# A change to a kernel

A Trainium2 kernel in Tile for eight cores. Each change is traced through the code before it is run; then its result is given, and at the end why.

## The inputs

From the reference program:

~~~python
kernel_name = 'mk_adaln_d1_jaxref_r8_479349'
_drawn_inputs = setup_float32
def setup_float32(seed: int=0):
    np.random.seed(seed)
    _w = jnp.asarray
    def _L0_attn_setup():
        import jax, jax.numpy as jnp
        import numpy as np
        B, S, H = (4, 256, 256)
        key = jax.random.key(0)
        k1, k2, k3 = jax.random.split(key, 3)
        xav_qkv = float(np.sqrt(6.0 / (H + 3 * H)))
        xav_out = float(np.sqrt(6.0 / (H + H)))
        return {'hidden_states': jax.random.normal(k1, (B, S, H), dtype=jnp.float32), 'w_qkv': jax.random.uniform(k2, (3 * H, H), minval=-xav_qkv, maxval=xav_qkv, dtype=jnp.float32), 'b_qkv': jnp.zeros((3 * H,), dtype=jnp.float32), 'w_out': jax.random.uniform(k3, (H, H), minval=-xav_out, maxval=xav_out, dtype=jnp.float32), 'b_out': jnp.zeros((H,), dtype=jnp.float32)}
    _L0_attn_in = _L0_attn_setup()
    def _L0_ffn_setup():
        import jax, jax.numpy as jnp
        import numpy as np
        GROUP_SIZE = 64
        def ternary_quant(w_fp32, g=GROUP_SIZE):
            w = w_fp32.astype(jnp.bfloat16)
            w_g = w.reshape(-1, g)
            scale = jnp.clip(jnp.mean(jnp.abs(w_g), axis=-1, keepdims=True), 1e-08, None)
            q = jnp.clip(jnp.round(w_g / scale), -1, 1)
            w_hat = (q * scale).reshape(w.shape)
            return w + jax.lax.stop_gradient(w_hat - w)
        def rms_norm(x):
            eps = jnp.finfo(x.dtype).eps.astype(jnp.float32)
            xf = x.astype(jnp.float32)
            inv = jax.lax.rsqrt(jnp.mean(xf * xf, axis=-1, keepdims=True) + eps)
            return (xf * inv).astype(x.dtype)
        key = jax.random.key(0)
        k1, k2, k3 = jax.random.split(key, 3)
        B, S, D = (2, 256, 256)
        H = 4 * D
        x = jax.random.normal(k1, (B, S, D), dtype=jnp.float32).astype(jnp.bfloat16)
        w_gate_up = jax.random.normal(k2, (2 * H, D), dtype=jnp.float32) * 0.02
        w_proj = jax.random.normal(k3, (D, H), dtype=jnp.float32) * 0.02
        return {'x': x, 'w_gate_up': w_gate_up, 'w_proj': w_proj}
    _L0_ffn_in = _L0_ffn_setup()
    _L0_c = _w((lambda *s: np.random.randn(*s).astype(np.float32) * 0.05)(2, 256))
    _L0_wmod = _w((lambda *s: np.random.randn(*s).astype(np.float32) * 0.05)(256, 6 * 256) * 256 ** (-0.5))
    _d = {'L0_attn_hidden_states': _L0_attn_in['hidden_states'], 'L0_attn_w_qkv': _L0_attn_in['w_qkv'], 'L0_attn_b_qkv': _L0_attn_in['b_qkv'], 'L0_attn_w_out': _L0_attn_in['w_out'], 'L0_attn_b_out': _L0_attn_in['b_out'], 'L0_ffn_w_gate_up': _L0_ffn_in['w_gate_up'], 'L0_ffn_w_proj': _L0_ffn_in['w_proj'], 'L0_c': _L0_c, 'L0_wmod': _L0_wmod}
    _x0 = _d['L0_attn_hidden_states']
    _d['L0_attn_hidden_states'] = jax.random.normal(jax.random.fold_in(jax.random.key(0), 1), (2, 512, 256), dtype=_x0.dtype)
    del _x0
    return _d
def setup_float32(seed=0):
    import zlib
    import numpy as np
    out = dict(_drawn_inputs(seed))
    spreads = {'L0_attn_b_qkv': (0.0, 0.333), 'L0_attn_b_out': (0.0, 0.338)}
    factors = {}
    for name, (base, spread) in spreads.items():
        noise = np.random.default_rng([zlib.crc32(name.encode()), seed]).standard_normal(out[name].shape)
        drawn = base * np.exp(spread * noise) if base else spread * noise
        out[name] = jnp.asarray(drawn.astype(out[name].dtype))
    for name, factor in factors.items():
        out[name] = (out[name] * factor).astype(out[name].dtype)
    return out
def setup_inputs():
    return {k: jnp.asarray(v).astype(jnp.bfloat16) for k, v in setup_float32(0).items()}
~~~

## The kernel

This version passes the check below.

~~~python
from contextlib import ExitStack
import concourse.bass as bass
from concourse import mybir
from concourse.libnrt import PhysicalAddress, get_dma_mask_from_physical, logical_to_physical_core_id
from concourse.masks import make_identity
BF = mybir.dt.bfloat16
F32 = mybir.dt.float32
I16 = mybir.dt.int16
ALU = mybir.AluOpType
AF = mybir.ActivationFunctionType
X = mybir.AxisListType.X
E = mybir.EngineType
def input_shard_spec():
    return {
        "L0_attn_hidden_states": ("core_a", None, None),
        "L0_c": ("core_a", None),
        "L0_ffn_w_gate_up": (("core_a", "core_b", "hbm"), None),
        "L0_ffn_w_proj": (None, ("core_a", "core_b", "hbm")),
    }
def kernel(tc, ins, outs):
    nc = tc.nc
    x, c = ins["L0_attn_hidden_states"], ins["L0_c"]
    wqkv, bqkv = ins["L0_attn_w_qkv"], ins["L0_attn_b_qkv"]
    wout, bout = ins["L0_attn_w_out"], ins["L0_attn_b_out"]
    wgu, wpj, wmod = ins["L0_ffn_w_gate_up"], ins["L0_ffn_w_proj"], ins["L0_wmod"]
    out = outs[0]
    T, V_, S_, G_, Y_ = nc.tensor, nc.vector, nc.scalar, nc.gpsimd, nc.sync
    with (
        tc.sbuf_pool(name="sb", bufs=1) as sb,
        tc.psum_pool(name="ps", bufs=1) as pp,
        ExitStack() as gather,
    ):
        def bank(b, dt=F32):
            return pp.tile([128, 512 if dt == F32 else 1024], dt, name="b%d" % b, tag="b%d" % b)
        def t(shape, dt, name):
            return sb.tile(shape, dt, name=name)
        x_all = t([128, 4, 256], BF, "x_all")
        wn = t([128, 768], BF, "wn")
        cT = t([128, 2], BF, "cT")
        wm = [t([128, 2, w], BF, "wm%d" % i) for i, w in enumerate((512, 256, 768))]
        wq = t([128, 6, 256], BF, "wq")
        wo = t([128, 2, 256], BF, "wo")
        brow = t([8, 128], BF, "brow")
        bq = t([128, 8], BF, "bq")
        ident = t([128, 128], BF, "ident")
        ones = t([128, 128], BF, "ones")
        epst = t([128, 2], F32, "epst")
        c0011 = t([128, 6], F32, "c0011")
        dmy = t([128, 512], BF, "dmy")
        dps = [bank(7)]
        def warm(n, w=512):
            for _ in range(n):
                T.matmul(dps[0][:, 0:w], lhsT=dmy[:, 0:128], rhs=dmy[:, 0:w], start=True, stop=True)
        yn = t([128, 3, 256], BF, "yn")
        yf = t([128, 4, 256], BF, "yf")
        wmr = wmod[:, :].rearrange("(k p) n -> p k n", p=128)
        wqr = wqkv[:, :].rearrange("(j p) d -> p j d", p=128)
        xr = x[0, :, :].rearrange("(p t) d -> p t d", p=128)
        with tc.manual_schedule(engines={E.PE, E.DVE, E.Activation, E.Pool, E.SP}):
            Y_.dma_start(out=x_all[:, 0:2, :], in_=xr[:, 0:2, :])
            S_.dma_start(out=x_all[:, 2:4, :], in_=xr[:, 2:4, :])
            Y_.dma_start(out=cT[:], in_=c[0, :].rearrange("(k p) -> p k", p=128))
            S_.dma_start(out=wq[:, 0:4, :], in_=wqr[:, 0:4, :])
            Y_.dma_start(out=wm[0][:], in_=wmr[:, :, 0:512])
            Y_.dma_start(out=wo[:], in_=wout[:, :].rearrange("(j p) d -> p j d", p=128))
            Y_.dma_start(out=wq[:, 4:6, :], in_=wqr[:, 4:6, :])
            Y_.dma_start(out=wm[1][:], in_=wmr[:, :, 512:768])
            Y_.dma_start(out=wn[:, 0:512].rearrange("p (a d) -> p a d", a=2), in_=wgu[:, :].rearrange("(a p) d -> p a d", p=128))
            Y_.dma_start(out=wn[:, 512:768].rearrange("p (a d) -> p a d", a=2), in_=wpj[:, :].rearrange("(a p) d -> p a d", p=128))
            Y_.dma_start(out=wm[2][:], in_=wmr[:, :, 768:1536])
            S_.preload_act_table_set("natural_log_exp_and_others")
            V_.memset(dmy[:], 0.0)
            V_.memset(ones[:], 1.0)
            V_.memset(yn[:], 0.0)
            V_.memset(c0011[:], 0.0)
            V_.memset(c0011[:, 2:4], 1.0)
            make_identity(nc, ident[:])
            G_.dma_start(out=brow[0:6, :], in_=bqkv[:].rearrange("(k p) -> k p", p=128))
            G_.dma_start(out=brow[6:8, :], in_=bout[:].rearrange("(k p) -> k p", p=128))
            G_.memset(epst[:, 0:1], 1e-5)
            G_.memset(epst[:, 1:2], 1.1920928955078125e-07)
            G_.memset(yf[:], 0.0)
            pid_pe = T.partition_id()
            warm(5)
            st = t([128, 4, 6], F32, "st")
            mv = t([128, 2, 2], F32, "mv")
            mv23 = [t([128, 2], F32, "mv%d" % i) for i in (2, 3)]
            rs = [t([128, w], F32, "rs%d" % i) for i, w in enumerate((2, 1, 1))]
            rl = t([128, 2], F32, "rl")
            rl23 = [t([128, 1], F32, "rl%d" % i) for i in (2, 3)]
            n1 = t([128, 4, 256], BF, "n1")
            ce = t([128, 2], F32, "ce")
            sc = t([128, 2], BF, "sc")
            V_.bn_stats(st[:, 0, :], x_all[:, 0, :])
            V_.bn_stats(st[:, 1, :], x_all[:, 1, :])
            V_.bn_aggr(mv[:, 0, :], st[:, 0, :])
            V_.bn_aggr(mv[:, 1, :], st[:, 1, :])
            S_.activation(ce[:], cT[:], AF.Exp, scale=-1.0)
            S_.activation(ce[:], ce[:], AF.Ln, bias=1.0)
            S_.activation(rl[:, 0:2], mv[:, 0:2, 1], AF.Ln, bias=epst[:, 0:1])
            S_.activation(ce[:], ce[:], AF.Exp, scale=-1.0)
            S_.activation(rs[0][:], rl[:, 0:2], AF.Exp, scale=-0.5)
            G_.tensor_tensor(sc[:], ce[:], cT[:], ALU.mult)
            V_.bn_stats(st[:, 2, :], x_all[:, 2, :])
            V_.bn_stats(st[:, 3, :], x_all[:, 3, :])
            V_.bn_aggr(mv23[0][:], st[:, 2, :])
            V_.bn_aggr(mv23[1][:], st[:, 3, :])
            for i in range(2):
                S_.activation(rl23[i][:], mv23[i][:, 1:2], AF.Ln, bias=epst[:, 0:1])
            for i in range(2):
                S_.activation(rs[1 + i][:], rl23[i][:], AF.Exp, scale=-0.5)
            upb = bank(1, BF)
            ap_ = bank(0)
            for m in range(2):
                for k in range(2):
                    T.matmul(ap_[:, m * 256:(m + 1) * 256], lhsT=wq[:, k, m * 128:(m + 1) * 128], rhs=wq[:, 2 + k, :], start=k == 0, stop=k == 1)
            As = t([128, 2, 256], BF, "As")
            S_.copy(As[:], ap_[:].rearrange("p (m d) -> p m d", m=2))
            tp, tpo = [bank(2, BF), bank(7, BF)], [bank(3, BF), bank(6, BF)]
            for i in range(4):
                V_.tensor_scalar(n1[:, i, :], x_all[:, i, :], mv[:, i, 0:1] if i < 2 else mv23[i - 2][:, 0:1], rs[0][:, i:i + 1] if i < 2 else rs[i - 1][:], ALU.subtract, ALU.mult)
            def ntr(i):
                for k in range(2):
                    T.transpose(tp[k][:, i * 128:(i + 1) * 128], n1[:, i, k * 128:(k + 1) * 128], ident[:])
            md = [t([128, 4], F32, "md0"), t([128, 6], F32, "md1")]
            gs = [t([128, 2], F32, "gs%d" % b) for b in range(2)]
            gm = [t([128, 2], F32, "gm%d" % b) for b in range(2)]
            gg = [t([128, 2], BF, "gg%d" % b) for b in range(2)]
            ugs = t([128, 2], F32, "ugs")
            def mod(dst, w, n):
                for j in range(n):
                    for k in range(2):
                        T.matmul(dst[:, j:j + 1], lhsT=w[:, k, j * 128:(j + 1) * 128], rhs=sc[:, k:k + 1], start=k == 0, stop=k == 1)
            def sh(b, k):
                return md[b][:, k:k + 1]
            def scl(b, k):
                return md[b][:, 2 + k:3 + k]
            def gate(b, raw):
                G_.tensor_scalar(gs[b][:], raw, 0.0, 0.5, ALU.is_ge, ALU.subtract)
                G_.tensor_tensor(gm[b][:], raw, gs[b][:], ALU.mult)
                G_.tensor_scalar(gm[b][:], gm[b][:], 0.125, 4.0, ALU.max, ALU.mult)
                G_.tensor_tensor(gg[b][:], gs[b][:], gm[b][:], ALU.mult)
            mp0 = bank(4)
            mod(mp0, wm[0], 4)
            ntr(0)
            wtp = bank(5, BF)
            for j in range(2):
                for k in range(2):
                    T.transpose(wtp[:, k * 256 + j * 128:k * 256 + (j + 1) * 128], wo[:, j, k * 128:(k + 1) * 128], ident[:])
            for k in range(2):
                T.transpose(tpo[k][:, 0:128], n1[:].rearrange("p t d -> p (t d)")[:, bass.ds((pid_pe % 4) * 256 + k * 128, 128)], ident[:])
            ntr(1)
            T.transpose(upb[:, 0:8], brow[:, :], ident[0:8, 0:8])
            ntr(2)
            ntr(3)
            V_.tensor_tensor(md[0][:], mp0[:, 0:4], c0011[:, 0:4], ALU.add)
            woT = t([128, 2, 256], BF, "woT")
            V_.tensor_copy(woT[:], wtp[:, 0:512].rearrange("p (k o) -> p k o", k=2))
            hq = [t([128, 128], BF, "hq%d" % k) for k in range(2)]
            hT = [t([128, 512], BF, "hT%d" % k) for k in range(2)]
            V_.tensor_scalar(hq[0][:], tpo[0][:, 0:128], scl(0, 0), sh(0, 0), ALU.mult, ALU.add)
            S_.activation(hq[1][:], tpo[1][:, 0:128], AF.Identity, scale=scl(0, 1), bias=sh(0, 1))
            V_.tensor_copy(bq[:], upb[:, 0:8])
            V_.tensor_scalar(hT[1][:], tp[1][:, 0:512], scl(0, 1), sh(0, 1), ALU.mult, ALU.add)
            S_.activation(hT[0][:], tp[0][:, 0:512], AF.Identity, scale=scl(0, 0), bias=sh(0, 0))
            bp_ = bank(5)
            def bmm(m):
                for k in range(2):
                    T.matmul(bp_[:, m * 256:(m + 1) * 256], lhsT=wq[:, 4 + k, m * 128:(m + 1) * 128], rhs=woT[:, k, :], start=k == 0, stop=k == 1)
            bmm(0)
            up_ = bank(1)
            qp = [bank(0), bank(3)]
            for m in range(2):
                for k in range(2):
                    T.matmul(qp[m][:, 0:128], lhsT=As[:, k, m * 128:(m + 1) * 128], rhs=hq[k][:], start=k == 0, stop=k == 1)
                if m == 0:
                    for m_ in range(2):
                        for k in range(2):
                            T.matmul(up_[:, m_:m_ + 1], lhsT=wq[:, 2 + k, m_ * 128:(m_ + 1) * 128], rhs=bq[:, k:k + 1], start=k == 0, stop=k == 1)
            bmm(1)
            ug = bank(4)
            mod(ug, wm[1], 2)
            V_.tensor_copy(ugs[:], up_[:, 0:2])
            qT = [t([128, 128], BF, "qT%d" % m) for m in range(2)]
            for m in range(2):
                V_.tensor_scalar(qT[m][:], qp[m][:, 0:128], ugs[:, m:m + 1], 0.0625, ALU.add, ALU.mult)
            Bs = t([128, 2, 256], BF, "Bs")
            for m in range(2):
                S_.copy(Bs[:, m, :], bp_[:, m * 256:(m + 1) * 256])
            V_.tensor_scalar(gs[0][:], ug[:, 0:2], 0.0, 0.5, ALU.is_ge, ALU.subtract)
            V_.tensor_tensor(gm[0][:], ug[:, 0:2], gs[0][:], ALU.mult)
            V_.tensor_scalar(gm[0][:], gm[0][:], 0.125, 4.0, ALU.max, ALU.mult)
            gsum = [t([128, 4], F32, "gsum%d" % i) for i in range(3)]
            gsc = [t([128, 4], F32, "gsc%d" % i) for i in range(3)]
            gri = [t([128, 4], F32, "gri%d" % i) for i in range(3)]
            qu = [t([128, 256], BF, "qu%d" % i) for i in range(3)]
            qr = [t([128, 256], BF, "qr%d" % i) for i in range(3)]
            wr = [t([128, 256], BF, "wr%d" % i) for i in range(3)]
            wsh = [t([128, 256], BF, "wsh%d" % i) for i in range(3)]
            def grp(z):
                return z.rearrange("p (g e) -> p g e", e=64)
            def gmean(e, i):
                e.tensor_reduce(gsum[i][:], grp(wn[:, i * 256:(i + 1) * 256]), X, ALU.add, apply_absolute_value=True)
            def ginv(i):
                V_.tensor_scalar(gsc[i][:], gsum[i][:], 1.0 / 64, 1e-8, ALU.mult, ALU.max)
                V_.reciprocal(gri[i][:], gsc[i][:])
            def gdiv(i):
                G_.tensor_tensor(grp(qu[i][:]), grp(wn[:, i * 256:(i + 1) * 256]), gri[i][:].broadcast_to([128, 4, 64]), ALU.mult)
            def ground(i):
                V_.tensor_scalar(qu[i][:], qu[i][:], -1.0, 1.0, ALU.max, ALU.min)
                V_.tensor_scalar(qr[i][:], qu[i][:], 12582912.0, 12582912.0, ALU.add, ALU.subtract)
            def gscale(i):
                G_.tensor_tensor(grp(wr[i][:]), grp(qr[i][:]), gsc[i][:].broadcast_to([128, 4, 64]), ALU.mult)
            gmean(V_, 0)
            V_.tensor_tensor(gg[0][:], gs[0][:], gm[0][:], ALU.mult)
            ginv(0)
            gdiv(0)
            gmean(V_, 1)
            ginv(1)
            sp_ = bank(6)
            T.matmul(sp_[:], lhsT=qT[0][:], rhs=hT[0][:], start=True, stop=False)
            T.matmul(sp_[:], lhsT=qT[1][:], rhs=hT[1][:], start=False, stop=True)
            bro = bank(0)
            for k in range(2):
                T.matmul(bro[0:1, 0:256], lhsT=bq[:, 4 + k:5 + k], rhs=woT[:, k, :], start=k == 0, stop=False)
            for k in range(2):
                T.matmul(bro[0:1, k * 128:(k + 1) * 128], lhsT=bq[:, 6 + k:7 + k], rhs=ident[:], start=False, stop=k == 1)
            brs = t([1, 256], BF, "brs")
            S_.copy(brs[:], bro[0:1, 0:256])
            nm = t([128, 1], F32, "nm")
            ground(0)
            V_.tensor_reduce(nm[:], sp_[:], X, ALU.max, negate=True)
            gscale(0)
            gdiv(1)
            vp = [bank(2), bank(7)]
            vs = [t([128, 2, 256], BF, "vs%d" % h) for h in range(2)]
            def vmm(i):
                z = vp[i // 2][:, (i % 2) * 256:(i % 2 + 1) * 256]
                for k in range(2):
                    T.matmul(z, lhsT=hT[k][:, i * 128:(i + 1) * 128], rhs=Bs[:, k, :], start=k == 0, stop=False)
                T.matmul(z, lhsT=ones[0:1, :], rhs=brs[:], start=False, stop=True)
            vmm(0)
            gap = bank(1)
            for k in range(2):
                T.matmul(gap[:, k * 128:(k + 1) * 128], lhsT=gg[0][:, k:k + 1].broadcast_to([128, 128]), rhs=ident[:], start=True, stop=True)
            vmm(1)
            GA = t([128, 256], F32, "GA")
            S_.copy(GA[:], gap[:, 0:256])
            mp1 = bank(5)
            mod(mp1, wm[2], 6)
            vmm(2)
            vmm(3)
            P = [t([128, 256], BF, "P%d" % h) for h in range(2)]
            PT = [t([128, 256], BF, "PT%d" % h) for h in range(2)]
            ptp = [bank(3, BF), bank(4, BF)]
            def ptr(h):
                for i in range(2):
                    T.transpose(ptp[h][:, i * 128:(i + 1) * 128], P[h][:, i * 128:(i + 1) * 128], ident[:])
            for h in range(2):
                S_.activation(P[h][:], sp_[:, h * 256:(h + 1) * 256], AF.Exp, bias=nm[:])
            for h in range(2):
                V_.tensor_tensor(vs[h][:], vp[h][:].rearrange("p (i d) -> p i d", i=2), GA[:].rearrange("p (i d) -> p i d", i=1).broadcast_to([128, 2, 256]), ALU.mult)
                if h == 0:
                    ground(1)
            gscale(1)
            wtq = bank(0, BF)
            def wtr(i):
                for k in range(2):
                    T.transpose(wtq[:, i * 256 + k * 128:i * 256 + (k + 1) * 128], wr[i][:, k * 128:(k + 1) * 128], ident[:])
            wtr(0)
            ptr(0)
            ptr(1)
            S_.copy(wsh[0][:], wtq[:, 0:256])
            S_.copy(PT[0][:], ptp[0][:, 0:256])
            V_.tensor_copy(PT[1][:], ptp[1][:, 0:256])
            wallg = [t([128, 8, 256], BF, "wallg%d" % a) for a in range(2)]
            wallp = t([128, 8, 256], BF, "wallp")
            cc = gather.enter_context(tc.collective(replica_groups=[list(range(8))], shared_outs=[wallg[0][:], wallg[1][:], wallp[:]], sems=3))
            def spread(i, dst):
                return cc.remote_dma_broadcast_einops(dst[:], wsh[i][:], remote_sem=cc.sems[i], repeat="R p f -> S p R f")
            incs = [spread(0, wallg[0])]
            xo = bank(1)
            T.matmul(xo[:, 0:256], lhsT=ident[:], rhs=x_all[:].rearrange("p t d -> p (t d)")[:, bass.ds((pid_pe % 4) * 256, 256)], start=True, stop=True)
            wtr(1)
            op_, rp = bank(6), bank(2)
            def pvm(i):
                T.matmul(op_[:, 0:256], lhsT=PT[i // 2][:, (i % 2) * 128:(i % 2 + 1) * 128], rhs=vs[i // 2][:, i % 2, :], start=i == 0, stop=i == 3)
            pvm(0)
            pvm(1)
            for i in range(4):
                T.matmul(rp[:, 0:1], lhsT=PT[i // 2][:, (i % 2) * 128:(i % 2 + 1) * 128], rhs=ones[:, 0:1], start=i == 0, stop=i == 3)
            pvm(2)
            pvm(3)
            rsum = t([128, 1], F32, "rsum")
            S_.copy(wsh[1][:], wtq[:, 256:512])
            incs.append(spread(1, wallg[1]))
            xb = t([128, 256], F32, "xb")
            S_.copy(xb[:], xo[:, 0:256])
            V_.tensor_tensor(md[1][:], mp1[:, 0:6], c0011[:], ALU.add)
            V_.reciprocal(rsum[:], rp[:, 0:1])
            gate(1, md[1][:, 4:6])
            dps[0] = bank(7)
            warm(5)
            gmean(V_, 2)
            ginv(2)
            x2 = t([128, 256], F32, "x2")
            V_.scalar_tensor_tensor(x2[:], op_[:, 0:256], rsum[:], xb[:], ALU.mult, ALU.add)
            gdiv(2)
            st2 = t([128, 6], F32, "st2")
            mv2 = t([128, 2], F32, "mv2")
            rs2 = t([128, 1], F32, "rs2")
            S_.preload_act_table_set("abs_reciprocal_sqrt_and_small")
            gbp = bank(3)
            for k in range(2):
                T.matmul(gbp[:, k * 128:(k + 1) * 128], lhsT=gg[1][:, k:k + 1].broadcast_to([128, 128]), rhs=ident[:], start=True, stop=True)
            GB = t([128, 256], F32, "GB")
            V_.bn_stats(st2[:], x2[:])
            V_.bn_aggr(mv2[:], st2[:])
            S_.activation(rs2[:], mv2[:, 1:2], AF.Abs_reciprocal_sqrt, bias=epst[:, 0:1])
            S_.copy(GB[:], gbp[:, 0:256])
            S_.preload_act_table_set("silu_and_others")
            n2 = [t([128, 128], BF, "n2%d" % k) for k in range(2)]
            ground(2)
            gscale(2)
            wtr(2)
            for k in range(2):
                V_.tensor_scalar(n2[k][:], x2[:, k * 128:(k + 1) * 128], mv2[:, 0:1], rs2[:], ALU.subtract, ALU.mult)
            V_.tensor_copy(wsh[2][:], wtq[:, 512:768])
            incs.append(spread(2, wallp))
            warm(3)
            t2 = [bank(2, BF), bank(4, BF)]
            for k in range(2):
                T.transpose(t2[k][:, 0:128], n2[k][:], ident[:])
            h2T = [t([128, 128], BF, "h2T%d" % k) for k in range(2)]
            for k in range(2):
                V_.tensor_scalar(h2T[k][:], t2[k][:, 0:128], scl(1, k), sh(1, k), ALU.mult, ALU.add)
            for i, w in enumerate((*wallg, wallp)):
                cc.wait_inc(cc.sems[i], incs[i], acquire=[w[:]])
            gather.close()
            hid = [t([128, 2, 128], BF, "hid%d" % q) for q in range(4)]
            sg = [t([128, 2, 128], F32, "sg%d" % q) for q in range(4)]
            def gmm(pt, base, q, i, k):
                T.matmul(pt[:, i * 128:(i + 1) * 128], lhsT=wallg[q // 2][:, base + 2 * (q % 2) + i, k * 128:(k + 1) * 128], rhs=h2T[k][:], start=k == 0, stop=k == 1)
            def gu(base, q, b):
                pt = bank(b)
                for i in range(2):
                    for k in range(2):
                        gmm(pt, base, q, i, k)
                return pt
            def pv(z):
                return z[:, 0:256].rearrange("p (j t) -> p j t", j=2)
            hsq = [t([128, 2, 128], BF, "hsq%d" % q) for q in range(4)]
            def mul(q, up):
                V_.tensor_tensor(hid[q][:], sg[q][:], pv(up), ALU.mult)
            def silu(q, gp):
                S_.activation(sg[q][:], pv(gp), AF.Silu)
            first = [(bank(b), base, q) for b, base, q in ((0, 0, 0), (1, 4, 0), (3, 0, 1), (5, 4, 1))]
            for pt, base, q in first:
                gmm(pt, base, q, 0, 0)
            for pt, base, q in first:
                gmm(pt, base, q, 0, 1)
                gmm(pt, base, q, 1, 0)
                gmm(pt, base, q, 1, 1)
                if base == 0:
                    silu(q, pt)
                else:
                    mul(q, pt)
            for q in (0, 1):
                V_.tensor_tensor(hsq[q][:], hid[q][:], hid[q][:], ALU.mult)
            g2, g3 = gu(0, 2, 6), gu(0, 3, 7)
            silu(2, g2)
            silu(3, g3)
            u2, u3 = gu(4, 2, 0), gu(4, 3, 1)
            V_.tensor_tensor(hid[2][:], sg[2][:], pv(u2), ALU.mult)
            V_.tensor_tensor(hid[3][:], sg[3][:], pv(u3), ALU.mult)
            for q in (2, 3):
                V_.tensor_tensor(hsq[q][:], hid[q][:], hid[q][:], ALU.mult)
            S_.preload_act_table_set("abs_reciprocal_sqrt_and_small")
            yy, ssp = bank(4), bank(2)
            def sumsq(q):
                for j in range(2):
                    T.matmul(ssp[:, 0:1], lhsT=hsq[q][:, j, :], rhs=ones[:, 0:1], start=q + j == 0, stop=q + j == 4)
            def ymm(q):
                for j in range(2):
                    T.matmul(yy[:, 0:256], lhsT=hid[q][:, j, :], rhs=wallp[:, 2 * (2 * (q % 2) + j) + q // 2, :], start=q + j == 0, stop=q + j == 4)
            ymm(0)
            ymm(1)
            ymm(2)
            sumsq(0)
            sumsq(1)
            ymm(3)
            sumsq(2)
            sumsq(3)
            rr = t([128, 1], F32, "rr")
            S_.activation(rr[:], ssp[:, 0:1], AF.Abs_reciprocal_sqrt, bias=epst[:, 1:2], scale=1.0 / 1024)
            yt = t([128, 256], F32, "yt")
            V_.tensor_tensor(yt[:], yy[:, 0:256], GB[:], ALU.mult)
            yo = t([128, 256], BF, "yo")
            V_.scalar_tensor_tensor(yo[:], yt[:], rr[:], x2[:], ALU.mult, ALU.add)
        outr = out[:, :, :].rearrange("b (p r) d -> b p r d", p=128)
        nc.sync.dma_start(out=outr[0][:, 0, :], in_=yo[:])
        with tc.collective(replica_groups=[list(range(8))], shared_outs=[yn[:], yf[:]], sems=2) as cc:
            sn, sf = cc.sems
            for arm in tc.SwitchCoreId([E.Pool], n=256):
                rank = arm.logical % 8
                phys = [logical_to_physical_core_id(arm.logical - rank + r, arm.node_id_4, trn_type="TRN2") for r in range(8)]
                masks = [get_dma_mask_from_physical(p, phys[0]) for p in phys]
                to = PhysicalAddress.from_phys(phys[0], node_id=arm.node_id_4)
                to = dict(pid=to.pnc, routing_id=to.rid, dma_engine_mask=masks[rank])
                if 0 < rank < 4:
                    cc.remote_dma(yn[:, rank - 1, :], yo[:], remote_sem=sn, **to)
                elif rank >= 4:
                    cc.remote_dma(yf[:, rank - 4, :], yo[:], remote_sem=sf, **to)
                if rank == 0:
                    cc.wait_entry_barrier(synchronizes=[yn[:], yf[:]])
                    cc.wait_inc(sn, sum(bin(m).count("1") for m in masks[1:4]), acquire=[yn[:]])
                    cc.wait_inc(sf, sum(bin(m).count("1") for m in masks[4:8]), acquire=[yf[:]])
        nc.sync.dma_start(out=outr[0][:, 1:4, :], in_=yn[:])
        nc.sync.dma_start(out=outr[1], in_=yf[:])
~~~

## The check

Each version is built for the chip and then run in the instruction-level simulator with its race detector on. The run must end, and the outputs must be finite and agree with the reference within bounds. A version can fail by a data race, a semaphore race, a deadlock, NaN or inf, wrong values, a read of memory that it has not written, or a refusal by the build. The simulator fills memory that was never written with NaN and refuses most reads of bytes that still belong to an earlier tile. Tile gives a tile its slot at its first write; tiles of one tag take their slots in the order in which the code first writes them, while other ready work may be reordered; a deadlock over slots is found when the kernel is built.

## Change 1, to the kernel above

~~~diff
--- before.py
+++ after.py
@@ -45,6 +45,7 @@
         ident = t([128, 128], BF, "ident")
         ones = t([128, 128], BF, "ones")
         epst = t([128, 2], F32, "epst")
+        hot = t([128, 2], BF, "hot")
         c0011 = t([128, 6], F32, "c0011")
         dmy = t([128, 512], BF, "dmy")
         dps = [bank(7)]
@@ -60,17 +61,20 @@
             Y_.dma_start(out=x_all[:, 0:2, :], in_=xr[:, 0:2, :])
             S_.dma_start(out=x_all[:, 2:4, :], in_=xr[:, 2:4, :])
             Y_.dma_start(out=cT[:], in_=c[0, :].rearrange("(k p) -> p k", p=128))
+            S_.dma_start(out=wn[:, 0:512].rearrange("p (a d) -> p a d", a=2), in_=wgu[:, :].rearrange("(a p) d -> p a d", p=128))
             S_.dma_start(out=wq[:, 0:4, :], in_=wqr[:, 0:4, :])
             Y_.dma_start(out=wm[0][:], in_=wmr[:, :, 0:512])
             Y_.dma_start(out=wo[:], in_=wout[:, :].rearrange("(j p) d -> p j d", p=128))
+            Y_.dma_start(out=wm[1][:], in_=wmr[:, :, 512:768])
             Y_.dma_start(out=wq[:, 4:6, :], in_=wqr[:, 4:6, :])
-            Y_.dma_start(out=wm[1][:], in_=wmr[:, :, 512:768])
-            Y_.dma_start(out=wn[:, 0:512].rearrange("p (a d) -> p a d", a=2), in_=wgu[:, :].rearrange("(a p) d -> p a d", p=128))
             Y_.dma_start(out=wn[:, 512:768].rearrange("p (a d) -> p a d", a=2), in_=wpj[:, :].rearrange("(a p) d -> p a d", p=128))
             Y_.dma_start(out=wm[2][:], in_=wmr[:, :, 768:1536])
             S_.preload_act_table_set("natural_log_exp_and_others")
             V_.memset(dmy[:], 0.0)
             V_.memset(ones[:], 1.0)
+            V_.memset(hot[:], 0.0)
+            V_.memset(hot[0:64, 0:1], 1.0)
+            V_.memset(hot[64:128, 1:2], 1.0)
             V_.memset(yn[:], 0.0)
             V_.memset(c0011[:], 0.0)
             V_.memset(c0011[:, 2:4], 1.0)
@@ -109,6 +113,13 @@
                 S_.activation(rl23[i][:], mv23[i][:, 1:2], AF.Ln, bias=epst[:, 0:1])
             for i in range(2):
                 S_.activation(rs[1 + i][:], rl23[i][:], AF.Exp, scale=-0.5)
+            gsc = [t([128, w], F32, "gsc%d" % i) for i, w in enumerate((8, 4))]
+            gri = [t([128, w], F32, "gri%d" % i) for i, w in enumerate((8, 4))]
+            absw = t([128, 512], BF, "absw")
+            tqg = bank(6, BF)
+            for j in range(4):
+                T.transpose(tqg[:, j * 128:(j + 1) * 128], wn[:, j * 128:(j + 1) * 128], ident[:])
+            S_.activation(absw[:], tqg[:, 0:512], AF.Abs)
             upb = bank(1, BF)
             ap_ = bank(0)
             for m in range(2):
@@ -140,116 +151,112 @@
                 G_.tensor_tensor(gm[b][:], raw, gs[b][:], ALU.mult)
                 G_.tensor_scalar(gm[b][:], gm[b][:], 0.125, 4.0, ALU.max, ALU.mult)
                 G_.tensor_tensor(gg[b][:], gs[b][:], gm[b][:], ALU.mult)
-            mp0 = bank(4)
+            msc = bank(4)
+            mp0, gps, ug, up_, wbv = (msc[:, 32 * i:32 * i + w] for i, w in enumerate((4, 8, 2, 2, 2)))
+            ntr(0)
+            ntr(1)
             mod(mp0, wm[0], 4)
-            ntr(0)
+            T.transpose(upb[:, 0:8], brow[:, :], ident[0:8, 0:8])
+            for j in range(4):
+                T.matmul(gps[:, 2 * j:2 * j + 2], lhsT=absw[:, j * 128:(j + 1) * 128], rhs=hot[:], start=True, stop=True)
             wtp = bank(5, BF)
+            for k in range(2):
+                T.transpose(tpo[k][:, 0:128], n1[:].rearrange("p t d -> p (t d)")[:, bass.ds((pid_pe % 4) * 256 + k * 128, 128)], ident[:])
             for j in range(2):
                 for k in range(2):
                     T.transpose(wtp[:, k * 256 + j * 128:k * 256 + (j + 1) * 128], wo[:, j, k * 128:(k + 1) * 128], ident[:])
-            for k in range(2):
-                T.transpose(tpo[k][:, 0:128], n1[:].rearrange("p t d -> p (t d)")[:, bass.ds((pid_pe % 4) * 256 + k * 128, 128)], ident[:])
-            ntr(1)
-            T.transpose(upb[:, 0:8], brow[:, :], ident[0:8, 0:8])
             ntr(2)
             ntr(3)
-            V_.tensor_tensor(md[0][:], mp0[:, 0:4], c0011[:, 0:4], ALU.add)
+            V_.tensor_tensor(md[0][:], mp0, c0011[:, 0:4], ALU.add)
+            V_.tensor_copy(bq[:], upb[:, 0:8])
+            for m in range(2):
+                for k in range(2):
+                    T.matmul(up_[:, m:m + 1], lhsT=wq[:, 2 + k, m * 128:(m + 1) * 128], rhs=bq[:, k:k + 1], start=k == 0, stop=k == 1)
+            V_.tensor_scalar(gsc[0][:], gps, 1.0 / 64, 1e-8, ALU.mult, ALU.max)
             woT = t([128, 2, 256], BF, "woT")
-            V_.tensor_copy(woT[:], wtp[:, 0:512].rearrange("p (k o) -> p k o", k=2))
+            V_.reciprocal(gri[0][:], gsc[0][:])
             hq = [t([128, 128], BF, "hq%d" % k) for k in range(2)]
             hT = [t([128, 512], BF, "hT%d" % k) for k in range(2)]
             V_.tensor_scalar(hq[0][:], tpo[0][:, 0:128], scl(0, 0), sh(0, 0), ALU.mult, ALU.add)
             S_.activation(hq[1][:], tpo[1][:, 0:128], AF.Identity, scale=scl(0, 1), bias=sh(0, 1))
-            V_.tensor_copy(bq[:], upb[:, 0:8])
+            V_.tensor_copy(woT[:], wtp[:, 0:512].rearrange("p (k o) -> p k o", k=2))
+            V_.tensor_copy(ugs[:], up_)
             V_.tensor_scalar(hT[1][:], tp[1][:, 0:512], scl(0, 1), sh(0, 1), ALU.mult, ALU.add)
             S_.activation(hT[0][:], tp[0][:, 0:512], AF.Identity, scale=scl(0, 0), bias=sh(0, 0))
             bp_ = bank(5)
             def bmm(m):
                 for k in range(2):
                     T.matmul(bp_[:, m * 256:(m + 1) * 256], lhsT=wq[:, 4 + k, m * 128:(m + 1) * 128], rhs=woT[:, k, :], start=k == 0, stop=k == 1)
-            bmm(0)
-            up_ = bank(1)
             qp = [bank(0), bank(3)]
             for m in range(2):
                 for k in range(2):
                     T.matmul(qp[m][:, 0:128], lhsT=As[:, k, m * 128:(m + 1) * 128], rhs=hq[k][:], start=k == 0, stop=k == 1)
-                if m == 0:
-                    for m_ in range(2):
-                        for k in range(2):
-                            T.matmul(up_[:, m_:m_ + 1], lhsT=wq[:, 2 + k, m_ * 128:(m_ + 1) * 128], rhs=bq[:, k:k + 1], start=k == 0, stop=k == 1)
+            mod(ug, wm[1], 2)
+            bmm(0)
             bmm(1)
-            ug = bank(4)
-            mod(ug, wm[1], 2)
-            V_.tensor_copy(ugs[:], up_[:, 0:2])
             qT = [t([128, 128], BF, "qT%d" % m) for m in range(2)]
             for m in range(2):
                 V_.tensor_scalar(qT[m][:], qp[m][:, 0:128], ugs[:, m:m + 1], 0.0625, ALU.add, ALU.mult)
             Bs = t([128, 2, 256], BF, "Bs")
             for m in range(2):
                 S_.copy(Bs[:, m, :], bp_[:, m * 256:(m + 1) * 256])
-            V_.tensor_scalar(gs[0][:], ug[:, 0:2], 0.0, 0.5, ALU.is_ge, ALU.subtract)
-            V_.tensor_tensor(gm[0][:], ug[:, 0:2], gs[0][:], ALU.mult)
-            V_.tensor_scalar(gm[0][:], gm[0][:], 0.125, 4.0, ALU.max, ALU.mult)
-            gsum = [t([128, 4], F32, "gsum%d" % i) for i in range(3)]
-            gsc = [t([128, 4], F32, "gsc%d" % i) for i in range(3)]
-            gri = [t([128, 4], F32, "gri%d" % i) for i in range(3)]
-            qu = [t([128, 256], BF, "qu%d" % i) for i in range(3)]
+            gsum = t([128, 4], F32, "gsum")
+            qu = [t([128, 256], F32, "qu%d" % i) for i in range(3)]
+            qm = t([128, 256], F32, "qm")
             qr = [t([128, 256], BF, "qr%d" % i) for i in range(3)]
             wr = [t([128, 256], BF, "wr%d" % i) for i in range(3)]
             wsh = [t([128, 256], BF, "wsh%d" % i) for i in range(3)]
             def grp(z):
                 return z.rearrange("p (g e) -> p g e", e=64)
-            def gmean(e, i):
-                e.tensor_reduce(gsum[i][:], grp(wn[:, i * 256:(i + 1) * 256]), X, ALU.add, apply_absolute_value=True)
-            def ginv(i):
-                V_.tensor_scalar(gsc[i][:], gsum[i][:], 1.0 / 64, 1e-8, ALU.mult, ALU.max)
-                V_.reciprocal(gri[i][:], gsc[i][:])
+            def per_group(z, i):
+                return (z[0][:, i * 4:i * 4 + 4] if i < 2 else z[1][:]).broadcast_to([128, 4, 64])
             def gdiv(i):
-                G_.tensor_tensor(grp(qu[i][:]), grp(wn[:, i * 256:(i + 1) * 256]), gri[i][:].broadcast_to([128, 4, 64]), ALU.mult)
-            def ground(i):
-                V_.tensor_scalar(qu[i][:], qu[i][:], -1.0, 1.0, ALU.max, ALU.min)
-                V_.tensor_scalar(qr[i][:], qu[i][:], 12582912.0, 12582912.0, ALU.add, ALU.subtract)
+                G_.tensor_tensor(grp(qu[i][:]), grp(wn[:, i * 256:(i + 1) * 256]), per_group(gri, i), ALU.mult)
+            def ground1(i):
+                V_.tensor_scalar(qu[i][:], qu[i][:], -1.0, 12582912.0, ALU.max, ALU.add)
+            def ground2(i):
+                V_.tensor_scalar(qr[i][:], qu[i][:], 12582912.0, 1.0, ALU.subtract, ALU.min)
             def gscale(i):
-                G_.tensor_tensor(grp(wr[i][:]), grp(qr[i][:]), gsc[i][:].broadcast_to([128, 4, 64]), ALU.mult)
-            gmean(V_, 0)
-            V_.tensor_tensor(gg[0][:], gs[0][:], gm[0][:], ALU.mult)
-            ginv(0)
+                G_.tensor_tensor(grp(wr[i][:]), grp(qr[i][:]), per_group(gsc, i), ALU.mult)
             gdiv(0)
-            gmean(V_, 1)
-            ginv(1)
+            gdiv(1)
+            V_.tensor_scalar(gs[0][:], ug, 0.0, 0.5, ALU.is_ge, ALU.subtract)
+            ground1(0)
+            V_.tensor_tensor(gm[0][:], ug, gs[0][:], ALU.mult)
+            ground2(0)
+            V_.scalar_tensor_tensor(gg[0][:], gm[0][:], 0.125, gs[0][:], ALU.max, ALU.mult)
+            gscale(0)
             sp_ = bank(6)
             T.matmul(sp_[:], lhsT=qT[0][:], rhs=hT[0][:], start=True, stop=False)
             T.matmul(sp_[:], lhsT=qT[1][:], rhs=hT[1][:], start=False, stop=True)
-            bro = bank(0)
-            for k in range(2):
-                T.matmul(bro[0:1, 0:256], lhsT=bq[:, 4 + k:5 + k], rhs=woT[:, k, :], start=k == 0, stop=False)
-            for k in range(2):
-                T.matmul(bro[0:1, k * 128:(k + 1) * 128], lhsT=bq[:, 6 + k:7 + k], rhs=ident[:], start=False, stop=k == 1)
-            brs = t([1, 256], BF, "brs")
-            S_.copy(brs[:], bro[0:1, 0:256])
             nm = t([128, 1], F32, "nm")
-            ground(0)
             V_.tensor_reduce(nm[:], sp_[:], X, ALU.max, negate=True)
-            gscale(0)
-            gdiv(1)
+            ground1(1)
+            ground2(1)
+            gscale(1)
             vp = [bank(2), bank(7)]
             vs = [t([128, 2, 256], BF, "vs%d" % h) for h in range(2)]
             def vmm(i):
                 z = vp[i // 2][:, (i % 2) * 256:(i % 2 + 1) * 256]
                 for k in range(2):
-                    T.matmul(z, lhsT=hT[k][:, i * 128:(i + 1) * 128], rhs=Bs[:, k, :], start=k == 0, stop=False)
-                T.matmul(z, lhsT=ones[0:1, :], rhs=brs[:], start=False, stop=True)
+                    T.matmul(z, lhsT=hT[k][:, i * 128:(i + 1) * 128], rhs=Bs[:, k, :], start=k == 0, stop=k == 1)
             vmm(0)
             gap = bank(1)
             for k in range(2):
                 T.matmul(gap[:, k * 128:(k + 1) * 128], lhsT=gg[0][:, k:k + 1].broadcast_to([128, 128]), rhs=ident[:], start=True, stop=True)
             vmm(1)
             GA = t([128, 256], F32, "GA")
-            S_.copy(GA[:], gap[:, 0:256])
-            mp1 = bank(5)
-            mod(mp1, wm[2], 6)
+            S_.activation(GA[:], gap[:, 0:256], AF.Copy, scale=4.0)
             vmm(2)
             vmm(3)
+            for j in range(2):
+                for k in range(2):
+                    T.matmul(wbv[:, j:j + 1], lhsT=woT[:, k, j * 128:(j + 1) * 128], rhs=bq[:, 4 + k:5 + k], start=k == 0, stop=k == 1)
+            gbc = t([128, 2], F32, "gbc")
+            gbi = t([128, 2], BF, "gbi")
+            mp1 = bank(5)
+            for _ in range(2):
+                T.matmul(mp1[:], lhsT=dmy[:, 0:128], rhs=dmy[:], start=True, stop=True)
             P = [t([128, 256], BF, "P%d" % h) for h in range(2)]
             PT = [t([128, 256], BF, "PT%d" % h) for h in range(2)]
             ptp = [bank(3, BF), bank(4, BF)]
@@ -260,19 +267,19 @@
                 S_.activation(P[h][:], sp_[:, h * 256:(h + 1) * 256], AF.Exp, bias=nm[:])
             for h in range(2):
                 V_.tensor_tensor(vs[h][:], vp[h][:].rearrange("p (i d) -> p i d", i=2), GA[:].rearrange("p (i d) -> p i d", i=1).broadcast_to([128, 2, 256]), ALU.mult)
-                if h == 0:
-                    ground(1)
-            gscale(1)
+            V_.tensor_tensor(gbc[:], wbv, bq[:, 6:8], ALU.add)
+            G_.tensor_tensor(gbi[:], gbc[:], gg[0][:], ALU.mult)
             wtq = bank(0, BF)
             def wtr(i):
                 for k in range(2):
                     T.transpose(wtq[:, i * 256 + k * 128:i * 256 + (k + 1) * 128], wr[i][:, k * 128:(k + 1) * 128], ident[:])
             wtr(0)
             ptr(0)
+            mod(mp1, wm[2], 6)
             ptr(1)
-            S_.copy(wsh[0][:], wtq[:, 0:256])
             S_.copy(PT[0][:], ptp[0][:, 0:256])
             V_.tensor_copy(PT[1][:], ptp[1][:, 0:256])
+            S_.copy(wsh[0][:], wtq[:, 0:256])
             wallg = [t([128, 8, 256], BF, "wallg%d" % a) for a in range(2)]
             wallp = t([128, 8, 256], BF, "wallp")
             cc = gather.enter_context(tc.collective(replica_groups=[list(range(8))], shared_outs=[wallg[0][:], wallg[1][:], wallp[:]], sems=3))
@@ -280,7 +287,11 @@
                 return cc.remote_dma_broadcast_einops(dst[:], wsh[i][:], remote_sem=cc.sems[i], repeat="R p f -> S p R f")
             incs = [spread(0, wallg[0])]
             xo = bank(1)
-            T.matmul(xo[:, 0:256], lhsT=ident[:], rhs=x_all[:].rearrange("p t d -> p (t d)")[:, bass.ds((pid_pe % 4) * 256, 256)], start=True, stop=True)
+            id4 = t([128, 128], BF, "id4")
+            G_.tensor_scalar(id4[:], ident[:], 4.0, None, ALU.mult)
+            T.matmul(xo[:, 0:256], lhsT=ident[:], rhs=x_all[:].rearrange("p t d -> p (t d)")[:, bass.ds((pid_pe % 4) * 256, 256)], start=True, stop=False)
+            for k in range(2):
+                T.matmul(xo[:, k * 128:(k + 1) * 128], lhsT=gbi[:, k:k + 1].broadcast_to([128, 128]), rhs=id4[:], start=False, stop=k == 1)
             wtr(1)
             op_, rp = bank(6), bank(2)
             def pvm(i):
@@ -301,8 +312,9 @@
             gate(1, md[1][:, 4:6])
             dps[0] = bank(7)
             warm(5)
-            gmean(V_, 2)
-            ginv(2)
+            V_.tensor_reduce(gsum[:], grp(wn[:, 512:768]), X, ALU.add, apply_absolute_value=True)
+            V_.tensor_scalar(gsc[1][:], gsum[:], 1.0 / 64, 1e-8, ALU.mult, ALU.max)
+            V_.reciprocal(gri[1][:], gsc[1][:])
             x2 = t([128, 256], F32, "x2")
             V_.scalar_tensor_tensor(x2[:], op_[:, 0:256], rsum[:], xb[:], ALU.mult, ALU.add)
             gdiv(2)
@@ -320,7 +332,8 @@
             S_.copy(GB[:], gbp[:, 0:256])
             S_.preload_act_table_set("silu_and_others")
             n2 = [t([128, 128], BF, "n2%d" % k) for k in range(2)]
-            ground(2)
+            ground1(2)
+            ground2(2)
             gscale(2)
             wtr(2)
             for k in range(2):
~~~

### Trace

1. Hunks in order.
 - `hot` [128,2] BF is added, with three DVE memsets.
 - The DMA of `wn[:, 0:512]` moves from the SP to the ACT queue. `wm[1]` and `wq[:, 4:6]` swap places.
 - `gsc`/`gri` become widths 8 and 4. `absw` and `tqg` (tag b6) are added, with four PE transposes and one ACT `AF.Abs`.
 - Bank 4 becomes one tile `msc`, cut into `mp0, gps, ug, up_, wbv`. PE and DVE work is reordered.
 - The quantiser becomes `ground1`/`ground2` with F32 `qu`. `qm` is declared. Gate 0 loses its factor 4.
 - `bro`/`brs` (bank 0) go. The bias goes through `wbv`, `gbc`, `gbi` and `id4` into `xo`. Two dummy matmuls write `mp1`.
 - Group 2 gets its sums inline.

2. Loads and `hot`. The ACT DMA writes `wn[:, 0:512]` and the SP DMA writes columns 512:768, so the bytes are disjoint. `hot` is cleared, then 0:64 of column 0 and 64:128 of column 1 are set to 1. Partition 64 is a quadrant start, and all 256 elements are written before PE reads them. The moved DMAs fill the same bytes from the same sources.

3. Are the group sums the same? `tqg[:, j*128:...]` holds block j of `wn` transposed: partition = d inside the half, column = weight row. For j=0, `gps[:, 0:2]` sums d 0..63 and 64..127 of gate rows. For j=1, columns 2:4 hold d 128..255. For j=3, columns 6:8 hold the last two groups of the a=1 rows. `per_group(z, 1)` takes 4:8, which matches. The Abs input is BF, so its BF output is exact, and PSUM sums in fp32. The Trainium skill lists abs as a filler in every activation set, so the preloaded set holds it.

4. Tag b6: first writes are `tqg`, then `tpo[1]`, then `sp_`, in PE code order. `tpo[1]` needs the ACT Abs to finish. That Abs waits only for DVE statistics feeding earlier ACT work and for the four PE transposes, all of which precede the `tpo` transposes. No cycle follows. The transposes are BF into a BF tile, with unit-step even runs.

5. Bank 4 columns: `mp0` 0:4, `gps` 32:40, `ug` 64:66, `up_` 96:98, `wbv` 128:130. Can a `start=True` spoil a neighbour? The PSUM page of the Trainium skill says the bits, not the data, are cleared over the bank, and harm comes only to a group still open. PE runs each k=0, k=1 pair back to back: `mp0` four pairs, `gps` four single matmuls, `up_` two pairs, `ug` two, `wbv` two. None is open when another starts. Every read slice equals a written slice.

6. Bank conflict between PE writes and DVE reads of `msc`? It is one tile, and Tile serializes two engines in one bank of a tensor. The resulting chain is: PE `mp0`, upb transpose, `gps`; DVE `md[0]`, `bq`; PE `up_`; DVE `gsc`, `gri`, `hq[0]`, `woT`, `ugs`; PE `qp`, then `ug`; DVE `gs[0]`, `gm[0]`; PE `wbv`; DVE `gbc`.
 - On PE between `gps` and `up_` stand the `tpo`, `wtp`, `ntr(2)` and `ntr(3)` transposes. None needs DVE work placed after `md[0]`.
 - `gm[0]` sits behind `ground1(0)`, which needs Pool `gdiv(0)`, which needs `gri[0]`, already done.
 - `nm` needs `sp_`, whose matmuls need `qT` and `hT`, both earlier on DVE and ACT.
 The chain only moves forward.

7. Does `ptp[1]` (tag b4) get its slot? Its first write is `ptr(1)`. The last access of `msc` is `V_.tensor_tensor(gbc[:], wbv, bq[:, 6:8], ALU.add)`, written earlier in the code. DVE reaches it after `vs`, which needs `vmm` and `GA`, all before `wtr(0)` on PE. Tag b1 now runs `upb`, `gap`, `xo`; tag b0 runs `ap_`, `qp[0]`, `wtq`; tag b5 runs `wtp`, `bp_`, `mp1`. Each reader of the older tile precedes the next first write.

8. Quantiser. max(q,-1)+12582912 is kept in F32 and rounds to an integer; the subtraction and min 1 give -1, 0 or 1. A q of 0.7 gives 1, 3.2 gives 3 then 1, and -2 gives -1. A BF `qu` would have lost the sum, but its declaration is now F32. Quotients near 0.5 are no longer rounded to BF first, so a few weights may differ from the old result. That is a small change in a branch added to a residual.

9. Gate 0. `gs` is ±0.5 and `gm` is |raw|/2. `gg` is max(gm, 0.125)·gs, one quarter of the old value. Both users restore it: `scale=4.0` into `GA` and `id4` for the bias. Gate 1 still uses `gate`, with its own 4.0. `scalar_tensor_tensor` has SBUF inputs from partition 0, so it meets the quadrant rule.

10. Bias. `wbv[:, j]` is output half j of wout·bv, and `gbc` adds bout from `bq[:, 6:8]`, which comes from `brow` rows 6 and 7. Softmax rows sum to one after `rsum`, so adding gate·bias once outside equals the removed row in v. `lhsT` broadcast `gbi` against `id4` gives 4·gbi[n] in column n of every row. The first `xo` matmul sets bits for columns 0:256; the next two have `start=False` and add on 0:128 and 128:256. `gbi` and `id4` are written on Pool before those matmuls. `gbc` has just one PSUM input. Pool reads only SBUF in `gdiv`, `gscale`, `gbi` and `id4`.

11. Does Pool block PE? `id4` stands after `spread(0, ...)`, which needs `wsh[0]`. ACT makes that after `PT[0]`, from `wtr(0)` and `ptr(0)`, both on PE before `xo`. No return edge appears.

12. Names: `ground(`, `gmean`, `ginv`, `bro` and `brs` have no remaining use. `gsc[1]` and `gri[1]` are filled before `gdiv(2)`. `mp1` columns 0:6 are overwritten by `mod` after the dummy matmuls, on the same queue. `qm` is neither written nor read, so it takes no slot. SBUF growth is a few KiB per partition.

13. Weighing: no fault stands. The riskiest access is the shared `msc` bank, closed by its pairs issued back to back and the one-tile bank ordering. Leftover doubt lies in the unused `qm` and in builder details of `AF.Copy` with a scale. The forecast is a pass.

Verdict before the run: it passes the check (chance of passing: 86 in 100).

### Result

The version passed the check.

## Why change 1 passed

A near version read memory that it had not written, or went out of bounds:

~~~text
concourse.bass_interp.WorkerFailure: Worker process crashed during simulation: 1 (exit code 1), 2 (exit code 1), 3 (exit code 1), 4 (exit code 1), 5 (exit code 1), 6 (exit code 1), 7 (exit code 1), 8 (exit code 1)
Worker 1 raised RuntimeError: Attempt to read data for sbuf tensor bq_109 (id: 15) accessed memory that's uninitialized
(The other workers' errors are in this exception's `raised`, and on stderr.)
~~~

From that version to this one:

~~~diff
--- before.py
+++ after.py
@@ -168,9 +168,9 @@
             ntr(2)
             ntr(3)
-            for m in range(2):
-                for k in range(2):
-                    T.matmul(up_[:, m:m + 1], lhsT=wq[:, 2 + k, m * 128:(m + 1) * 128], rhs=bq[:, k:k + 1], start=k == 0, stop=k == 1)
             V_.tensor_tensor(md[0][:], mp0, c0011[:, 0:4], ALU.add)
             V_.tensor_copy(bq[:], upb[:, 0:8])
+            for m in range(2):
+                for k in range(2):
+                    T.matmul(up_[:, m:m + 1], lhsT=wq[:, 2 + k, m * 128:(m + 1) * 128], rhs=bq[:, k:k + 1], start=k == 0, stop=k == 1)
             V_.tensor_scalar(gsc[0][:], gps, 1.0 / 64, 1e-8, ALU.mult, ALU.max)
             woT = t([128, 2, 256], BF, "woT")
~~~

The place most easily broken is the hand-over of `bq` to the `up_` matmuls, which this change moves. In this version `V_.tensor_copy(bq[:], upb[:, 0:8])` is written before the loop with `rhs=bq[:, k:k + 1]`, so the reads depend on that write and the DVE copy of the transposed `brow` is waited for.

The near version has the same four matmuls in front of that copy. Tile takes read-after-write dependencies from the accesses already traced, so a read traced before its only write has no producer to wait for. Its message names this tensor: "sbuf tensor bq_109 (id: 15) accessed memory that's uninitialized". The message does not name the instruction; the printed difference moves only the `up_` matmuls, and every other read of `bq` stands after the copy, so they are the reader. The rule comes from the message and from Tile's access tracking.

The other risk, five small results in one bank, holds because each group in `msc`, a start/stop pair or for `gps` a single matmul, is issued without another group of that bank between. The Trainium skill says `first_mm` clears bits, not data, and spoils only a group still accumulating. The moved bias holds too: `gbi` carries a quarter of the gate times the bias, `id4` restores the 4, and the softmax weights sum to one after `rsum`.

On a chip. No chip run of this version is shown, and a pass in the simulator leaves that open.

The trace in hindsight. The forecast was right. Steps 5 and 6 decided the bank-4 packing. Step 6 lists "DVE `md[0]`, `bq`; PE `up_`", the order the near version breaks, though it treats it only as a link in a chain, not as first write before first read.

Step 3 is false in calling the j=0 rows "gate rows": a core holds 256 consecutive rows of the 2048, so they are gate rows on ranks 0 to 3 and up rows on ranks 4 to 7; the sums are right either way. Step 4 has its order right but is short: "first writes are `tqg`, then `tpo[1]`, then `sp_`" leaves out `op_` and the tile of `g2`, which follow on tag b6. Its "waits only for DVE statistics" is too narrow, since earlier ACT work also reads the loaded `cT` and `epst`, which Pool writes; neither closes a cycle. Step 7 is likewise short: "Tag b1 now runs `upb`, `gap`, `xo`" and "tag b0 runs `ap_`, `qp[0]`, `wtq`" omit the later `bank(1)` and `bank(0)` tiles of `first` and of `u2, u3`, and its list for tag b5 omits the `bank(5)` tile of `first`.

Step 13's doubts about `qm` and `AF.Copy` with a scale are settled by the pass for build and simulator.

To carry over. When matmuls are moved across the copy that fills their operand, check that the operand's first write still stands before its first read in the code, because a read traced earlier has no producer to wait for.
